# Last batch step: attention run in two query halves, with the output stages of the first half overlapped with the second

A Trainium2 kernel in raw Bass, reviewed for correctness before it was run.

## The reference

~~~python
import numpy as np
import jax
import jax.numpy as jnp
def _softmax(x, axis=-1):
    return jax.nn.softmax(x, axis=axis)
def _gelu(x):
    return jax.nn.gelu(x, approximate=True)
def _silu(x):
    return jax.nn.silu(x)
def _sigmoid(x):
    return jax.nn.sigmoid(x)
def _layernorm(x, axis=-1, eps=1e-05):
    m = jnp.mean(x, axis=axis, keepdims=True)
    v = jnp.var(x, axis=axis, keepdims=True)
    return (x - m) / jnp.sqrt(v + eps)
def _scatter_add(tgt, idx, src, axis=0):
    return tgt.at[idx].add(src)
def _segment_sum(src, seg, n):
    return jax.ops.segment_sum(src, seg, n)
kernel_name = 'mk_adaln_ffn_d1_seqx_r4_5651e8'
def setup_inputs(seed: int=0):
    np.random.seed(seed)
    _w = jnp.asarray
    def _rec_inputs():
        import jax
        import jax.numpy as jnp
        _rk = jax.random.key(seed)
        x = 7.22e-05 + 1 * jax.random.normal(jax.random.fold_in(_rk, 1), (8, 512, 256), jnp.float32)
        _lenS = 512 - jax.random.randint(jax.random.fold_in(_rk, 7), (8,), 0, max(1, 512 // 4) + 1, jnp.int32)
        _lenS2 = 512 - jax.random.randint(jax.random.fold_in(_rk, 8), (8,), 0, max(1, 512 // 4) + 1, jnp.int32)
        cond_2048 = 0.997298 + 0.498944 * jax.random.normal(jax.random.fold_in(_rk, 11), (8, 512), jnp.float32)
        return (x, cond_2048)
    x, cond_2048 = _rec_inputs()
    def _L0_cond_setup():
        import jax, jax.numpy as jnp
        import numpy as np
        EPS_IN = 1e-05
        EPS_DM = 1e-08
        def _dcoef(weight, style):
            return jax.lax.rsqrt(jnp.einsum('oi,bi->bo', jnp.square(weight), jnp.square(style)) + EPS_DM)
        key = jax.random.key(seed)
        ks = jax.random.split(key, 7)
        B, S, H = (8, 256, 256)
        lim = 1.0 / np.sqrt(H)
        u = lambda k, shp: jax.random.uniform(k, shp, jnp.float32, -lim, lim)
        return {'x': jax.random.normal(ks[0], (B, S, H), jnp.float32), 'q_weight': u(ks[1], (H, H)), 'k_weight': u(ks[2], (H, H)), 'v_weight': u(ks[3], (H, H)), 'w_weight': u(ks[4], (H, H)), 'u_weight': u(ks[5], (H, H)), 'styles': jax.random.normal(ks[6], (B, 2 * H), jnp.float32) * 0.5 + 1.0, 'num_heads': 16}
    _L0_cond_all = _L0_cond_setup()
    _L0_cond_in = {k: v for k, v in _L0_cond_all.items() if k in ('q_weight', 'k_weight', 'v_weight', 'w_weight', 'u_weight')}
    del _L0_cond_all
    def _L0_ffn_setup():
        import jax, jax.numpy as jnp
        import numpy as np
        INT8_MAX = 127.0
        def _absmax_scale(x, axes):
            amax = jnp.max(jnp.abs(x), axis=axes, keepdims=True)
            return jnp.maximum(amax, 1e-12) / INT8_MAX
        key = jax.random.key(seed)
        k1, k2 = jax.random.split(key)
        lhs = jax.random.normal(k1, (4, 2048, 256), dtype=jnp.float32)
        rhs = jax.random.normal(k2, (256, 256), dtype=jnp.float32)
        return {'lhs': lhs, 'rhs': rhs}
    _L0_ffn_all = _L0_ffn_setup()
    _L0_ffn_in = {k: v for k, v in _L0_ffn_all.items() if k in ('rhs',)}
    del _L0_ffn_all
    return {'x': x, 'cond_2048': cond_2048, 'L0_cond_q_weight': _L0_cond_in['q_weight'], 'L0_cond_k_weight': _L0_cond_in['k_weight'], 'L0_cond_v_weight': _L0_cond_in['v_weight'], 'L0_cond_w_weight': _L0_cond_in['w_weight'], 'L0_cond_u_weight': _L0_cond_in['u_weight'], 'L0_ffn_rhs': _L0_ffn_in['rhs']}
def reference(x, cond_2048, L0_cond_q_weight, L0_cond_k_weight, L0_cond_v_weight, L0_cond_w_weight, L0_cond_u_weight, L0_ffn_rhs):
    import jax
    import jax.numpy as jnp
    def _L0_cond_ref(x, q_weight, k_weight, v_weight, w_weight, u_weight, styles, num_heads):
        import jax, jax.numpy as jnp
        import numpy as np
        EPS_IN = 1e-05
        EPS_DM = 1e-08
        def _dcoef(weight, style):
            return jax.lax.rsqrt(jnp.einsum('oi,bi->bo', jnp.square(weight), jnp.square(style)) + EPS_DM)
        B, S, H = x.shape
        nh = num_heads
        d = H // nh
        scale = jnp.asarray(d, x.dtype) ** (-0.5)
        s1 = styles[:, :H]
        s2 = styles[:, H:]
        x = x * s1[:, None, :]
        mu = jnp.mean(x, axis=-1, keepdims=True)
        var = jnp.mean(jnp.square(x - mu), axis=-1, keepdims=True)
        x = (x - mu) * jax.lax.rsqrt(var + EPS_IN)
        q_dc = _dcoef(q_weight, s1)
        k_dc = _dcoef(k_weight, s1)
        v_dc = _dcoef(v_weight, s1)
        w_dc = _dcoef(w_weight, s2)
        u_dc = _dcoef(u_weight, s2)
        def heads(t):
            return t.reshape(B, S, nh, d).transpose(0, 2, 1, 3)
        q = heads(jnp.einsum('bsh,oh->bso', x, q_weight) * q_dc[:, None, :])
        k = heads(jnp.einsum('bsh,oh->bso', x, k_weight) * k_dc[:, None, :])
        v_flat = jnp.einsum('bsh,oh->bso', x, v_weight) * v_dc[:, None, :] * s2[:, None, :]
        skip = v_flat
        v = heads(v_flat)
        attn = jnp.einsum('bhqd,bhkd->bhqk', q, k) * scale
        attn = jax.nn.softmax(attn, axis=-1)
        out = jnp.einsum('bhqk,bhkd->bhqd', attn, v).transpose(0, 2, 1, 3).reshape(B, S, H)
        out = jnp.einsum('bsh,oh->bso', out, w_weight) * w_dc[:, None, :]
        skip = jnp.einsum('bsh,oh->bso', skip, u_weight) * u_dc[:, None, :]
        return out + skip
    def _L0_ffn_ref(lhs, rhs):
        import jax, jax.numpy as jnp
        import numpy as np
        INT8_MAX = 127.0
        def _absmax_scale(x, axes):
            amax = jnp.max(jnp.abs(x), axis=axes, keepdims=True)
            return jnp.maximum(amax, 1e-12) / INT8_MAX
        lhs_scale = _absmax_scale(lhs, (2,))
        rhs_scale = _absmax_scale(rhs, (0,))
        q_lhs = jnp.clip(jnp.round(lhs / lhs_scale), -INT8_MAX, INT8_MAX).astype(jnp.int8)
        q_rhs = jnp.clip(jnp.round(rhs / rhs_scale), -INT8_MAX, INT8_MAX).astype(jnp.int8)
        acc = jax.lax.dot_general(q_lhs, q_rhs, (((2,), (0,)), ((), ())), preferred_element_type=jnp.int32)
        return acc.astype(jnp.float32) * lhs_scale * rhs_scale
    x = x + _L0_ffn_ref(_L0_cond_ref(x, L0_cond_q_weight, L0_cond_k_weight, L0_cond_v_weight, L0_cond_w_weight, L0_cond_u_weight, cond_2048, 16), L0_ffn_rhs)
    return x
_drawn_inputs = setup_inputs
def setup_inputs(seed=0):
    import zlib
    import numpy as np
    out = dict(_drawn_inputs(seed))
    spreads = {}
    factors = {}
    for name, (base, spread) in spreads.items():
        noise = np.random.default_rng([zlib.crc32(name.encode()), seed]).standard_normal(out[name].shape)
        drawn = base * np.exp(spread * noise) if base else spread * noise
        out[name] = jnp.asarray(drawn.astype(out[name].dtype))
    for name, factor in factors.items():
        out[name] = (out[name] * factor).astype(out[name].dtype)
    return out
~~~

## The kernel before

This version passed the check below.

Parts that the change does not touch are left out, as marked.

~~~python
from contextlib import ExitStack
import concourse.bass as bass
from concourse import mybir
F32 = mybir.dt.float32
F32R = mybir.dt.float32r
BF16 = mybir.dt.bfloat16
I32 = mybir.dt.int32
ALU = mybir.AluOpType
ACT = mybir.ActivationFunctionType
AX = mybir.AxisListType
P = 128
INT8_MAX = 127.0
BF16_ONES = 0x803F80 / 2.0 ** 23
MAGIC = 1.5 * 2.0 ** 23
EPS_NORM, EPS_DEMOD, EPS_AMAX = 1e-5, 1e-8, 1e-12
SAFE_SCORE = 60.0
Q_PARTS = (0, 0, 0, 1, 1, 2)
K_PARTS = (2, 0, 1, 1, 0, 0)
UPPER_BITS = -4096
PART_PRODUCTS = ((0, 0), (0, 1), (1, 0))
WQ, WK, WV, WW, WU = range(5)
class Tally:
# ... lines 23 to 32 left out
def adaln_ffn_kernel(nc, x, cond, wq, wk, wv, ww, wu, rhs, out):
    B, S, H = x.shape
    NH, D = 16, H // 16
    KT = S // P
    HC = H // P
    G = NH // 4
    HG = P // D
    NB = len(Q_PARTS)
    BIAS = NB * D
    ROWS = BIAS + 3
    DV = 32
    ROUNDS = G * KT
    UNITS = 2 * ROUNDS
    SETUP_USES, ROW_USES, RHS_USES, A_USES, Z_USES = 7, 2, 3, 12, 12
    STEP_USES = A_USES + Z_USES
    NW = 3
    M_USES = NH * KT + 1
    STACK = 2 * NB * 16
    no_shift_dram = nc.dram_tensor("no_shift_dram", (3, NH, S), BF16).ap()
    rows_dram = nc.dram_tensor("rows_dram", (B, 3, H), F32).ap()
    ctx = ExitStack()
    with ctx:
        def sb(name, shape, dt=F32):
            return ctx.enter_context(nc.sbuf_tensor(name, shape, dt))
        def sem(name):
            return ctx.enter_context(nc.semaphore(name))
# ... lines 59 to 129 left out
        scores = ctx.enter_context(nc.psum_tensor("scores", [P, 4, S], F32))
        o_acc = ctx.enter_context(nc.psum_tensor("o_acc", [P, S], F32))
        work = ctx.enter_context(nc.psum_tensor("work", [P, NW, S], F32))
# ... lines 133 to 155 left out
        FULL = ([("on", q) for q in range(KT)] + [("ot", i) for i in range(2)] + [("xt", c) for c in range(HC)]
                + [("rows", n) for n in range(ROW_USES)] + [("rhs", n) for n in range(RHS_USES)]
                + [("y", 0), ("y", 1), ("q", 0), ("k", 0), ("q", 1), ("fold", 0), ("k", 1), ("v", 0), ("bound", 0)]
                + [("v", k) for k in range(1, KT)] + [("yqt", i) for i in range(2)] + [("ffn", 0), ("ffn", 1)])
        A_KINDS = ("xt", "fold", "q", "k", "bound", "v")
        assert len(FULL) == STEP_USES + ROW_USES + RHS_USES
        def uses(has_a, has_z, prologue=False):
            def kept(kind):
                own = {"rows": prologue, "rhs": not prologue and not has_z}
                return own[kind] if kind in own else has_a if kind in A_KINDS else has_z
            return {u: n for n, u in enumerate([u for u in FULL if kept(u[0])])}
        def uses_before(t):
            return t * STEP_USES + (FIRST_STEP + A_USES + RHS_USES - STEP_USES)
        FIRST_STEP = SETUP_USES + A_USES + ROW_USES
        PAIRS = (B - 2) // 2
        def run_steps(eng, step, tally=None, per_turn=0):
            step(None, 0, has_a=True, has_z=False, base=SETUP_USES, bank=SETUP_USES, prologue=True)
            step(0, 0, has_a=True, has_z=False, base=FIRST_STEP, bank=FIRST_STEP)
            with eng.Fori(0, PAIRS) as pair:
                if tally is not None:
                    tally.loop(pair, per_turn)
                for odd in range(2):
                    t = pair * 2 + (1 + odd)
                    step(t, (1 + odd) % 2, has_a=True, has_z=True, base=uses_before(t), bank=uses_before(1 + odd))
            if tally is not None:
                tally.end_loop(PAIRS)
            step(B - 1, (B - 1) % 2, has_a=False, has_z=True, base=uses_before(B - 1), bank=uses_before(B - 1))
        LAST_Z = uses_before(B - 1) + Z_USES
        block = ctx.enter_context(nc.Block())
        @block.sync
        def _(sp):
            def load_x(a):
                sp.dma_start(x_sb[:, :, :], x[a].rearrange("(k p) h -> p k h", p=P)).then_inc(x_loaded, 16)
                sp.dma_start(rows[:, 0, :], cond[a, 0:H].partition_broadcast(P)).then_inc(style_loaded, 16)
            def load_rows(a):
                sp.dma_start(rows[:, 1:4, :], rows_dram[a].partition_broadcast(P)).then_inc(rows_loaded, 16)
            sp.sem_inc(res_added, 2)
            for m, w in ((WQ, wq), (WV, wv), (WU, wu)):
                sp.dma_start(w_nat[:, m, :, :], w.rearrange("(c p) i -> p c i", p=P)).then_inc(w_loaded[m], 16)
            load_x(0)
            sp.dma_start(wv_nat[:, :, :], wv.rearrange("(c p) i -> p c i", p=P)).then_inc(wv_loaded, 16)
# ... lines 197 to 203 left out
            def wait(semaphore, value):
                sp.wait_ge(semaphore, value)
                sp.sem_inc(spare, 1)
            def step(t, par, has_a, has_z, base, bank, prologue=False):
                a = 0 if prologue else t + 1
                pa = 0 if prologue else 1 - par
                if has_a:
                    if not prologue:
                        wait(v_ready, a * KT)
                        wait(wd_ready, a)
                        if has_z:
# ... lines 215 to 221 left out
                if has_a:
                    if not prologue and not (isinstance(t, int) and t == 0):
                        wait(exp_done, t * UNITS)
                    for n in range(4):
                        if n == (2 if prologue else 3):
                            wait(flag_ready, a + 1)
                            small = sp.value_load(flag[0:1, 0:1], min_val=0, max_val=1)
                            with sp.If(small == 1):
                                sp.dma_start(q_stack[BIAS:ROWS, pa, :, :], no_shift_dram[:, :, :]
                                             ).then_inc(shift_loaded, 48)
                            sp.nop()
                        g, is_k = n // 2, n % 2
                        stack, which = (k_stack, K_PARTS) if is_k else (q_stack, Q_PARTS)
                        for part, part_ready in enumerate((hi_ready, mid_ready, low_ready)):
                            wait(part_ready, a * 4 + (n + 1))
                            for j in range(NB):
                                if which[j] == part:
                                    sp.dma_start(stack[j * D:(j + 1) * D, pa, g * HG:(g + 1) * HG, :],
                                                 parts[:, n, part, :]).then_inc(stack_loaded[g], 16)
                    with sp.If(small == 0):
                        wait(shift_ready, a + 1)
                        for j in range(3):
                            sp.dma_start(q_stack[BIAS + j:BIAS + j + 1, pa, :, :], shift[:, j, :]
                                         ).then_inc(shift_loaded, 16)
                    sp.nop()
            run_steps(sp, step)
# ... lines 248 to 256 left out
        def _(pool):
# ... lines 258 to 265 left out
            nc.gpsimd.dma_start(no_shift_dram.rearrange("j h t -> h j t"), no_shift.bitcast(BF16)
                                ).then_inc(pool_stored, 16)
            nc.gpsimd.memset(v_aug[:, :, :, :, :], 1.0).then_inc(ones_ready, 1)
            pool.wait_ge(ones_ready, 2)
            nc.gpsimd.memset(k_stack[BIAS:ROWS, :, :, :].rearrange("p b h t -> p (b h t)").bitcast(F32),
                             BF16_ONES).then_inc(ones_ready, 1)
            pool.wait_ge(pool_setup, 2)
            pool.wait_ge(ones_ready, 3)
            def step(t, par, has_a, has_z, base, bank, prologue=False):
                at = uses(has_a, has_z, prologue)
                a = 0 if prologue else t + 1
                pa = 0 if prologue else 1 - par
                if has_a:
# ... lines 279 to 298 left out
                    if has_z:
                        pool.wait_ge(work_ready, base + (at[("y", 1)] + 1))
                    pool.wait_ge(rows_loaded, a * 16 + 16)
                    for c in range(HC):
# ... lines 303 to 321 left out
        def _(act):
            act.dma_start(cond_nat, cond[:, :]).then_inc(cond_loaded, 16)
            for m, w in ((WK, wk), (WW, ww)):
                act.dma_start(w_nat[:, m, :, :], w.rearrange("(c p) i -> p c i", p=P)).then_inc(w_loaded[m], 16)
            act.dma_start(rhs_nat[:, :, :], rhs.rearrange("(c p) o -> p c o", p=P)).then_inc(rhs_loaded, 16)
            for m in range(5):
                act.wait_ge(wt_ready, m + 1)
                nc.scalar.activation(w_sq[:, m, :, :], w_t[m], ACT.Square).then_inc(w_sq_ready, 1)
            act.wait_ge(demod_summed, 1)
            nc.scalar.activation(demod[:, :, :], demod_sum[:, :, :], ACT.Sqrt).then_inc(root_ready, 1)
            def high_part(a, n, base, bank, at, prologue):
                use = at[("k" if n % 2 else "q", n // 2)]
                act.wait_ge(work_ready, base + (use + 1))
                if n % 2 == 0:
                    act.wait_ge(col_ready, a + 1)
                if not prologue:
                    act.wait_ge(stack_loaded[n // 2], a * STACK)
                scale = col_now[:, n // 2:n // 2 + 1] if n % 2 == 0 else 1.0
                nc.scalar.activation(parts[:, n, 0, :], work[:, (bank + use) % NW, :], ACT.Copy,
                                     scale=scale).then_inc(hi_ready, 1)
            def save_o(t, g):
                act.wait_ge(pv_done, t * ROUNDS + KT * (g + 1))
                nc.scalar.activation(o_t[:, g, :], o_acc[:, :], ACT.Copy).then_inc(o_saved, 1)
            def step(t, par, has_a, has_z, base, bank, prologue=False):
                at = uses(has_a, has_z, prologue)
                if prologue:
                    for n in range(4):
                        high_part(0, n, base, bank, at, True)
                    return
                for r in range(ROUNDS):
                    for u in (2 * r, 2 * r + 1):
                        act.wait_ge(st_ready, t * UNITS + (u + 1))
                        if u % 2 == 0 and (r >= 2 or has_z):
                            act.wait_ge(pv_done, t * ROUNDS + (r - 1))
                        pair = 2 * (u % 2)
                        nc.scalar.activation(probs[:, r % 2, pair:pair + 2, :], scores[:, pair:pair + 2, :],
                                             ACT.Exp).then_inc(exp_done, 1)
                    if r % KT == 0 and r > 0:
                        save_o(t, r // KT - 1)
                    if r == 0 and has_z:
                        save_o(t - 1, G - 1)
                    if has_a and 7 <= r <= 10:
                        high_part(t + 1, r - 7, base, bank, at, False)
            run_steps(act, step)
            save_o(B - 1, G - 1)
        @block.vector
        def _(dve):
            chain = Tally(dve_step)
            def link(instruction):
                instruction.then_inc(dve_step, 1)
                chain.count += 1
                dve.wait_ge(dve_step, chain.value())
            def use_wait(n):
                dve.wait_ge(work_ready, n + 1)
            def bank_of(n):
                return work[:, n % NW, :]
            def split(hi, lo, value):
                top = upper[:, :] if len(hi.shape) == 2 else upper[:, :].rearrange("p (c o) -> p c o", c=HC)
                link(nc.vector.tensor_scalar(top.bitcast(I32), value.bitcast(I32), UPPER_BITS, None, ALU.bitwise_and))
                nc.vector.tensor_copy(hi, top)
# ... lines 382 to 469 left out
            dve.wait_ge(ones_ready, 3)
            def step(t, par, has_a, has_z, base, bank, prologue=False):
                at = uses(has_a, has_z, prologue)
                a = 0 if prologue else t + 1
                pa = 0 if prologue else 1 - par
                pz = 1 - par
                def ready(kind, n):
                    use = at[(kind, n)]
                    dve.wait_ge(work_ready, base + (use + 1))
                    return work[:, (bank + use) % NW, :]
                def v_and_skip(k):
# ... lines 481 to 483 left out
                    nc.vector.tensor_tensor(skip[:, pa, k, :], both[:, H:2 * H], rows[:, 3, :], ALU.mult
                                            ).then_inc(v_ready, 1)
                    dve.wait_ge(v_ready, a * KT + (k + 1))
                    dve.sem_inc(work_freed, 1)
                if has_a and not prologue:
# ... lines 489 to 507 left out
                if has_a:
# ... lines 509 to 543 left out
                    if not prologue:
                        dve.wait_ge(m_ready, a * M_USES)
                        dve.wait_ge(shift_loaded, a * 48)
                    nc.vector.tensor_scalar(flag[:, :], bound[:, :], SAFE_SCORE * SAFE_SCORE, None, ALU.is_le
                                            ).then_inc(flag_ready, 1)
# ... lines 549 to 555 left out
            def row_shift(a):
# ... lines 557 to 561 left out
                with dve.Else():
                    for k in range(KT):
                        for h in range(NH):
                            n = k * NH + h
                            dve.wait_ge(m_ready, a * M_USES + (n + 1))
                            nc.vector.reduce_max(row_max[:, k, h:h + 1], work[:, n % NW, :], AX.X).then_inc(m_freed, 1)
                    dve.wait_ge(m_ready, a * M_USES + M_USES)
                    m_t = work[0:NH, 0, :]
                    nc.vector.tensor_scalar(shift[:, 0, :], m_t, -1.0, None, ALU.mult)
                    dve.drain()
                    nc.vector.scalar_tensor_tensor(shift_rest[:, :], m_t, -1.0, shift[:, 0, :], ALU.mult, ALU.subtract)
                    dve.drain()
                    nc.vector.tensor_copy(shift[:, 1, :], shift_rest[:, :])
                    dve.drain()
                    nc.vector.tensor_tensor(shift[:, 2, :], shift_rest[:, :], shift[:, 1, :], ALU.subtract
                                            ).then_inc(m_freed, 1)
                    dve.wait_ge(m_freed, a * M_USES + M_USES)
                    dve.sem_inc(spare, 1)
                dve.sem_inc(shift_ready, 1)
            def z_normalise(ready):
                for q in range(KT):
                    o = ready("on", q).rearrange("p (h e) -> p h e", e=DV)
                    link(nc.vector.reciprocal(inv_den[:, q, :], o[:, :, D]))
                    link(nc.vector.tensor_tensor(o_nat[:, q, :].rearrange("p (h d) -> p h d", d=D), o[:, :, 0:D],
                                                 inv_den[:, q, :].unsqueeze(2).broadcast_to([P, NH, D]), ALU.mult))
                    dve.sem_inc(on_ready, 1)
                    dve.sem_inc(work_freed, 1)
            def z_features(ready):
                for i in range(2):
                    link(nc.vector.tensor_copy(o_t2[:, :, 2 * i * P:2 * (i + 1) * P],
                                               ready("ot", i).rearrange("p (c t) -> p c t", c=HC)))
                    dve.sem_inc(ot_ready, 1)
                    dve.sem_inc(work_freed, 1)
            def z_quantise(ready, pz):
                for i in range(2):
                    two = slice(2 * i, 2 * i + 2)
                    y = y_q[:, two, :]
                    link(nc.vector.tensor_tensor(y, ready("y", i).rearrange("p (k o) -> p k o", k=2),
                                                 skip[:, pz, two, :], ALU.add))
                    dve.sem_inc(work_freed, 1)
                    link(nc.vector.tensor_reduce(amax[:, two], y, AX.X, ALU.max, apply_absolute_value=True))
                    link(nc.vector.tensor_scalar(y_scale[:, two], amax[:, two], EPS_AMAX, 1.0 / INT8_MAX,
                                                 ALU.max, ALU.mult))
                    link(nc.vector.reciprocal(y_inv[:, two], y_scale[:, two]))
                    for k in range(2):
                        last = nc.vector.tensor_scalar(y_q[:, 2 * i + k, :], y[:, k, :],
                                                       y_inv[:, 2 * i + k:2 * i + k + 1], -INT8_MAX,
                                                       ALU.mult, ALU.max)
                    link(last)
                    nc.vector.tensor_scalar(y_q[:, two, :], y_q[:, two, :], INT8_MAX, MAGIC, ALU.min, ALU.add
                                            ).then_inc(yq_ready, 1)
            def z_product(z, ready):
                for i in range(2):
                    link(nc.vector.tensor_scalar(y_qt[:, :, 2 * i * P:2 * (i + 1) * P],
                                                 ready("yqt", i).rearrange("p (c t) -> p c t", c=HC), MAGIC, None,
                                                 ALU.subtract))
                    dve.sem_inc(yqt_ready, 1)
                    dve.sem_inc(work_freed, 1)
                dve.wait_ge(pool_stored, z * 16 + 16)
                for i in range(2):
                    bank = ready("ffn", i)
                    for k in range(2):
                        q = 2 * i + k
                        last = nc.vector.scalar_tensor_tensor(res[:, q, :], bank[:, k * H:(k + 1) * H],
                                                              y_scale[:, q:q + 1], rhs_scale_row[:, :],
                                                              ALU.mult, ALU.mult)
                    link(last)
                    dve.sem_inc(work_freed, 1)
                    dve.sem_inc(res_ready, 1)
            run_steps(dve, step, chain, DVE_LINKS)
            at = uses(False, True)
            def ready(kind, n):
                use = at[(kind, n)]
                dve.wait_ge(work_ready, LAST_Z + use + 1)
                return work[:, (LAST_Z + use) % NW, :]
            z_normalise(ready)
            z_features(ready)
            z_quantise(ready, (B - 1) % 2)
            z_product(B - 1, ready)
        @block.tensor
        def _(pe):
            def transpose(dst, src, rows=P):
                return nc.tensor.transpose(dst, src, ident[0:rows, 0:rows])
            def claim(n):
                if n >= NW:
                    pe.wait_ge(work_freed, n - NW + 1)
                return work[:, n % NW, :]
            pe.wait_ge(const_ready, 2)
            pe.wait_ge(cond_loaded, 16)
            bank = claim(0)
            for c in range(2 * HC):
                last = transpose(bank[:, c * B:(c + 1) * B], cond_nat[:, c * P:(c + 1) * P], rows=B)
            last.then_inc(work_ready, 1)
            for m in range(5):
                pe.wait_ge(w_loaded[m], 16)
                bank = claim(1 + m)
                for oc in range(HC):
                    for c in range(HC):
                        last = transpose(bank[:, c * H + oc * P:c * H + (oc + 1) * P],
                                         w_nat[:, m, oc, c * P:(c + 1) * P])
                last.then_inc(work_ready, 1)
            bank = claim(6)
            for m in range(5):
                pe.wait_ge(w_sq_ready, m + 1)
                style = 0 if m <= WV else HC
                for g in range(HC):
                    for c in range(HC):
                        last = nc.tensor.matmul(bank[:, (m * HC + g) * B:(m * HC + g + 1) * B],
                                                w_sq[:, m, c, g * P:(g + 1) * P], cond_sq[:, style + c, :],
                                                start=(c == 0), stop=(c == HC - 1))
            last.then_inc(work_ready, 1)
            def keep_clock():
                for _ in range(4):
                    nc.tensor.matmul(scores[:, 0, 0:P], ones[:, :], ident[:, :], start=True, stop=True)
            def step(t, par, has_a, has_z, base, bank, prologue=False):
                at = uses(has_a, has_z, prologue)
                a = 0 if prologue else t + 1
                pa = 0 if prologue else 1 - par
                def claimed(kind, n):
                    use = at[(kind, n)]
                    pe.wait_ge(work_freed, base + (use - NW + 1))
                    return work[:, (bank + use) % NW, :]
                fills = {}
                if has_z:
                    fills |= z_fills(t - 1, 1 - par, claimed)
                if has_a:
                    fills |= a_fills(a, pa, claimed, base + (at[("v", KT - 1)] + 1))
                if prologue:
                    demodulation_rows(claimed, fills)
                    for r in sorted(fills):
                        fills[r]()
                    return
                if not has_z:
                    fills[2] = fills.pop(4)
                    fills |= right_operand_fills(claimed)
                for r in range(ROUNDS):
                    scores_of(t, par, r, has_z)
                    if r > 0:
                        values_of(t, par, r - 1, has_z)
                    elif has_z:
                        values_of(t - 1, 1 - par, ROUNDS - 1, True)
                    if r in fills:
                        fills[r]()
            def demodulation_rows(claimed, fills):
                fills.pop(4)()
                pe.wait_ge(demod_ready, 1)
                for n, ms in enumerate(((WV, WW), (WU,))):
                    bank = claimed("rows", n)
                    for i, m in enumerate(ms):
                        for g in range(HC):
                            last = transpose(bank[0:B, i * H + g * P:i * H + (g + 1) * P], demod[:, m * HC + g, :])
                    last.then_inc(work_ready, 1)
                keep_clock()
            def right_operand_fills(claimed):
                def features_on_free():
                    pe.wait_ge(rhs_loaded, 16)
                    bank = claimed("rhs", 0)
                    for kc in range(HC):
                        for c in range(HC):
                            last = transpose(bank[:, c * H + kc * P:c * H + (kc + 1) * P],
                                             rhs_nat[:, kc, c * P:(c + 1) * P])
                    last.then_inc(work_ready, 1)
                def rounded_back():
                    pe.wait_ge(rhs_ready, 1)
                    bank = claimed("rhs", 1)
                    for c in range(HC):
                        for kc in range(HC):
                            last = transpose(bank[:, kc * H + c * P:kc * H + (c + 1) * P],
                                             rhs_t[:, c, kc * P:(kc + 1) * P])
                    last.then_inc(work_ready, 1)
                    bank = claimed("rhs", 2)
                    for c in range(HC):
                        last = nc.tensor.matmul(bank[:, c * P:(c + 1) * P], ones[:, :], rhs_diag[:, c, :],
                                                start=True, stop=True)
                    last.then_inc(work_ready, 1)
                return {3: features_on_free, 5: rounded_back}
            def scores_of(t, par, r, later):
                g, kt = r // KT, r % KT
                if r == 0:
                    pe.wait_ge(shift_loaded, t * 48 + 48)
                if r % (ROUNDS // HC) == 0:
                    pe.wait_ge(stack_loaded[r // (ROUNDS // HC)], t * STACK + STACK)
                for u in (2 * r, 2 * r + 1):
                    if later or u >= 2:
                        pe.wait_ge(exp_done, t * UNITS + (u - 1))
                    for i in range(2):
                        j = 2 * (u % 2) + i
                        h = 4 * g + j
                        last = nc.tensor.matmul(scores[:, j, :], k_stack[0:ROWS, par, h, kt * P:(kt + 1) * P],
                                                q_stack[0:ROWS, par, h, :], start=True, stop=True)
                    last.then_inc(st_ready, 1)
            def values_of(t, par, r, later):
                g, kt = r // KT, r % KT
                if r == 0:
                    pe.wait_ge(v_ready, t * KT + KT)
                if kt == 0 and (later or g > 0):
                    pe.wait_ge(o_saved, t * G + g)
                pe.wait_ge(exp_done, t * UNITS + 2 * (r + 1))
                for j in range(4):
                    last = nc.tensor.matmul(o_acc[DV * j:DV * (j + 1), :], v_aug[:, par, kt, 4 * g + j, :],
                                            probs[:, r % 2, j, :], start=(kt == 0), stop=(kt == KT - 1))
                last.then_inc(pv_done, 1)
            def a_fills(a, pa, claimed, uses_done):
                def x_transposed():
                    pe.wait_ge(xn_ready, a + 1)
                    for c in range(HC):
                        bank = claimed("xt", c)
                        for k in range(KT):
                            last = transpose(bank[:, k * P:(k + 1) * P], x_sb[:, k, c * P:(c + 1) * P])
                        last.then_inc(work_ready, 1)
                def projected(kind, g):
                    if kind == "q" and g == 0:
                        pe.wait_ge(xt_ready, a * 2 + 2)
                    bank = claimed(kind, g)
                    m = WQ if kind == "q" else WK
                    operands = [(qk_w[:, i, m, c, g * P:(g + 1) * P], x_t[:, j, c, :])
                                for c in range(HC) for i, j in PART_PRODUCTS]
                    for n, (lhs, right) in enumerate(operands):
                        last = nc.tensor.matmul(bank, lhs, right, start=(n == 0), stop=(n == len(operands) - 1))
                    last.then_inc(work_ready, 1)
                def skip_matrix():
                    pe.wait_ge(wvs_ready, a + 1)
                    bank = claimed("fold", 0)
                    for hc in range(HC):
                        for c in range(HC):
                            last = nc.tensor.matmul(bank[:, hc * H:(hc + 1) * H], wv_scaled[:, c, hc * P:(hc + 1) * P],
                                                    w_t[WU][:, c, :], start=(c == 0), stop=(c == HC - 1))
                    last.then_inc(work_ready, 1)
                def values(k, done=True):
                    if k == 0:
                        pe.wait_ge(fold_ready, a + 1)
# ... lines 793 to 797 left out
                    if done:
                        last.then_inc(work_ready, 1)
                def norms_and_values():
                    pe.wait_ge(squares_ready, a + 1)
# ... lines 802 to 808 left out
                    last = transpose(norms[0:1, 0:P], norm_max[:, :])
                    last.then_inc(work_ready, 2)
                def values_and_maxima():
                    values(2)
# ... lines 813 to 817 left out
            def row_maxima(a, pa, uses_done):
# ... lines 819 to 823 left out
                with pe.Else():
                    pe.wait_ge(work_freed, uses_done)
                    for g in range(HC):
                        pe.wait_ge(stack_loaded[g], a * STACK + STACK)
                    for k in range(KT):
                        for h in range(NH):
                            n = k * NH + h
                            if n >= NW:
                                pe.wait_ge(m_freed, a * M_USES + (n - NW + 1))
                            nc.tensor.matmul(work[:, n % NW, :], q_stack[0:BIAS, pa, h, k * P:(k + 1) * P],
                                             k_stack[0:BIAS, pa, h, :], start=True, stop=True).then_inc(m_ready, 1)
                    pe.wait_ge(m_freed, a * M_USES + (M_USES - 1))
                    for k in range(KT):
                        last = transpose(work[0:NH, 0, k * P:(k + 1) * P], row_max[:, k, :])
                    last.then_inc(m_ready, 1)
                    pe.wait_ge(m_freed, a * M_USES + M_USES)
                pe.nop()
            def z_fills(z, pz, claimed):
                def transpose_pair(bank, src, i):
                    for c in range(HC):
                        for k in range(2):
                            last = transpose(bank[:, (2 * c + k) * P:(2 * c + k + 1) * P],
                                             src[:, 2 * i + k, c * P:(c + 1) * P])
                    last.then_inc(work_ready, 1)
                def to_natural(q):
                    if q == 0:
                        pe.wait_ge(o_saved, z * G + G)
                    bank = claimed("on", q)
                    for g in range(G):
                        last = transpose(bank[:, g * P:(g + 1) * P], o_t[:, g, q * P:(q + 1) * P])
                    last.then_inc(work_ready, 1)
                def to_features():
                    for i in range(2):
                        pe.wait_ge(on_ready, z * KT + 2 * (i + 1))
                        transpose_pair(claimed("ot", i), o_nat, i)
                def projected(i):
                    pe.wait_ge(ot_ready, z * 2 + (i + 1))
                    if i == 0:
                        pe.wait_ge(wd_ready, z + 1)
                    bank = claimed("y", i)
                    for k in range(2):
                        tok = slice((2 * i + k) * P, (2 * i + k + 1) * P)
                        operands = [(o_t2[:, c, tok], w_demod[:, pz, c, :]) for c in range(HC)]
                        for n, (lhs, right) in enumerate(operands):
                            last = nc.tensor.matmul(bank[:, k * H:(k + 1) * H], lhs, right, start=(n == 0),
                                                    stop=(n == len(operands) - 1))
                    last.then_inc(work_ready, 1)
                def quantised_transposed():
                    for i in range(2):
                        pe.wait_ge(yq_ready, z * 2 + (i + 1))
                        transpose_pair(claimed("yqt", i), y_q, i)
                def int_product(i):
                    pe.wait_ge(yqt_ready, z * 2 + (i + 1))
                    bank = claimed("ffn", i)
                    for k in range(2):
                        tok = slice((2 * i + k) * P, (2 * i + k + 1) * P)
                        for c in range(HC):
                            last = nc.tensor.matmul(bank[:, k * H:(k + 1) * H], y_qt[:, c, tok], rhs_q[:, c, :],
                                                    start=(c == 0), stop=(c == HC - 1))
                    last.then_inc(work_ready, 1)
                def pair(f, i, j):
                    def both():
                        f(i)
                        f(j)
                    return both
                return {1: pair(to_natural, 0, 1), 2: pair(to_natural, 2, 3), 3: to_features,
                        5: lambda: projected(0), 6: lambda: projected(1), 14: quantised_transposed,
                        15: pair(int_product, 0, 1)}
            run_steps(pe, step)
            values_of(B - 1, (B - 1) % 2, ROUNDS - 1, True)
            at = uses(False, True)
            fills = z_fills(B - 1, (B - 1) % 2, lambda kind, n: claim(LAST_Z + at[(kind, n)]))
            for r in sorted(fills):
                fills[r]()
DVE_LINKS = 80
_INS = ['x', 'cond_2048', 'L0_cond_q_weight', 'L0_cond_k_weight', 'L0_cond_v_weight', 'L0_cond_w_weight',
        'L0_cond_u_weight', 'L0_ffn_rhs']
def kernel(**inputs):
    import numpy as _np
    import concourse.bacc as _bacc
    from concourse import mybir as _mybir
    from concourse.bass_utils import run_bass_kernel_spmd as _run
    nc = _bacc.Bacc("TRN2", target_bir_lowering=False, num_devices=1)
    arrays, args = {}, []
    for name in _INS:
        a = _np.ascontiguousarray(inputs[name])
        arrays[f"in_{name}_dram"] = a
        args.append(nc.dram_tensor(f"in_{name}_dram", a.shape, _mybir.dt.from_np(a.dtype), kind="ExternalInput").ap())
    shape = inputs['x'].shape
    o = nc.dram_tensor("out_0_dram", shape, _mybir.dt.float32, kind="ExternalOutput").ap()
    adaln_ffn_kernel(nc, *args, o)
    r = _run(nc, [arrays], core_ids=[0])
    return r.results[0]["out_0_dram"]
~~~

## The change

The last batch element has no next element to prepare, so its output stages used to run as a serial tail after attention. The change splits that step into two halves of 256 queries. Each of 32 windows packs four heads into two score banks, and the attention output alternates between the two column halves of `o_acc`, so one half can be saved while the other accumulates. The natural, feature, projection, quantise and product stages of queries 0..255 are then issued inside windows 18 to 28, which leaves only the second half after the loop.

~~~diff
--- before.py
+++ after.py
@@ -180,8 +180,11 @@
             if tally is not None:
                 tally.end_loop(PAIRS)
             step(B - 1, (B - 1) % 2, has_a=False, has_z=True, base=uses_before(B - 1), bank=uses_before(B - 1))
         LAST_Z = uses_before(B - 1) + Z_USES
+        LAST_AT = {use: LAST_Z + n for n, use in enumerate(
+            use for i in range(2)
+            for use in (("on", 2 * i), ("on", 2 * i + 1), ("ot", i), ("y", i), ("yqt", i), ("ffn", i)))}
         block = ctx.enter_context(nc.Block())
         @block.sync
         def _(sp):
             def load_x(a):
@@ -347,8 +350,11 @@
                 if prologue:
                     for n in range(4):
                         high_part(0, n, base, bank, at, True)
                     return
+                if not has_a:
+                    last_step(t)
+                    return
                 for r in range(ROUNDS):
                     for u in (2 * r, 2 * r + 1):
                         act.wait_ge(st_ready, t * UNITS + (u + 1))
                         if u % 2 == 0 and (r >= 2 or has_z):
@@ -361,10 +367,25 @@
                     if r == 0 and has_z:
                         save_o(t - 1, G - 1)
                     if has_a and 7 <= r <= 10:
                         high_part(t + 1, r - 7, base, bank, at, False)
+            def save_half(n):
+                half_q, g = n // G, n % G
+                act.wait_ge(pv_done, (B - 1) * ROUNDS + KT * (n + 1))
+                nc.scalar.activation(o_t[:, g, half_q * S // 2:(half_q + 1) * S // 2],
+                                     o_acc[:, (n % 2) * S // 2:(n % 2 + 1) * S // 2], ACT.Copy).then_inc(o_saved, 1)
+            def last_step(t):
+                for w in range(2 * ROUNDS):
+                    act.wait_ge(st_ready, t * UNITS + (w + 1))
+                    act.wait_ge(pv_done, t * ROUNDS + (w - 1))
+                    nc.scalar.activation(probs[:, w % 2, 0:2, :], scores[:, 2 * (w % 2):2 * (w % 2) + 2, :],
+                                         ACT.Exp).then_inc(exp_done, 1)
+                    if w == 0:
+                        save_o(t - 1, G - 1)
+                    elif w % KT == 0:
+                        save_half(w // KT - 1)
             run_steps(act, step)
-            save_o(B - 1, G - 1)
+            save_half(2 * G - 1)
         @block.vector
         def _(dve):
             chain = Tally(dve_step)
             def link(instruction):
@@ -577,24 +598,24 @@
                                             ).then_inc(m_freed, 1)
                     dve.wait_ge(m_freed, a * M_USES + M_USES)
                     dve.sem_inc(spare, 1)
                 dve.sem_inc(shift_ready, 1)
-            def z_normalise(ready):
-                for q in range(KT):
+            def z_normalise(ready, tiles=range(KT)):
+                for q in tiles:
                     o = ready("on", q).rearrange("p (h e) -> p h e", e=DV)
                     link(nc.vector.reciprocal(inv_den[:, q, :], o[:, :, D]))
                     link(nc.vector.tensor_tensor(o_nat[:, q, :].rearrange("p (h d) -> p h d", d=D), o[:, :, 0:D],
                                                  inv_den[:, q, :].unsqueeze(2).broadcast_to([P, NH, D]), ALU.mult))
                     dve.sem_inc(on_ready, 1)
                     dve.sem_inc(work_freed, 1)
-            def z_features(ready):
-                for i in range(2):
+            def z_features(ready, pairs=(0, 1)):
+                for i in pairs:
                     link(nc.vector.tensor_copy(o_t2[:, :, 2 * i * P:2 * (i + 1) * P],
                                                ready("ot", i).rearrange("p (c t) -> p c t", c=HC)))
                     dve.sem_inc(ot_ready, 1)
                     dve.sem_inc(work_freed, 1)
-            def z_quantise(ready, pz):
-                for i in range(2):
+            def z_quantise(ready, pz, pairs=(0, 1)):
+                for i in pairs:
                     two = slice(2 * i, 2 * i + 2)
                     y = y_q[:, two, :]
                     link(nc.vector.tensor_tensor(y, ready("y", i).rearrange("p (k o) -> p k o", k=2),
                                                  skip[:, pz, two, :], ALU.add))
@@ -609,17 +630,17 @@
                                                        ALU.mult, ALU.max)
                     link(last)
                     nc.vector.tensor_scalar(y_q[:, two, :], y_q[:, two, :], INT8_MAX, MAGIC, ALU.min, ALU.add
                                             ).then_inc(yq_ready, 1)
-            def z_product(z, ready):
-                for i in range(2):
+            def z_product(z, ready, pairs=(0, 1)):
+                for i in pairs:
                     link(nc.vector.tensor_scalar(y_qt[:, :, 2 * i * P:2 * (i + 1) * P],
                                                  ready("yqt", i).rearrange("p (c t) -> p c t", c=HC), MAGIC, None,
                                                  ALU.subtract))
                     dve.sem_inc(yqt_ready, 1)
                     dve.sem_inc(work_freed, 1)
                 dve.wait_ge(pool_stored, z * 16 + 16)
-                for i in range(2):
+                for i in pairs:
                     bank = ready("ffn", i)
                     for k in range(2):
                         q = 2 * i + k
                         last = nc.vector.scalar_tensor_tensor(res[:, q, :], bank[:, k * H:(k + 1) * H],
@@ -628,17 +649,16 @@
                     link(last)
                     dve.sem_inc(work_freed, 1)
                     dve.sem_inc(res_ready, 1)
             run_steps(dve, step, chain, DVE_LINKS)
-            at = uses(False, True)
             def ready(kind, n):
-                use = at[(kind, n)]
-                dve.wait_ge(work_ready, LAST_Z + use + 1)
-                return work[:, (LAST_Z + use) % NW, :]
-            z_normalise(ready)
-            z_features(ready)
-            z_quantise(ready, (B - 1) % 2)
-            z_product(B - 1, ready)
+                dve.wait_ge(work_ready, LAST_AT[(kind, n)] + 1)
+                return work[:, LAST_AT[(kind, n)] % NW, :]
+            for i in range(2):
+                z_normalise(ready, (2 * i, 2 * i + 1))
+                z_features(ready, (i,))
+                z_quantise(ready, (B - 1) % 2, (i,))
+                z_product(B - 1, ready, (i,))
         @block.tensor
         def _(pe):
             def transpose(dst, src, rows=P):
                 return nc.tensor.transpose(dst, src, ident[0:rows, 0:rows])
@@ -689,8 +709,11 @@
                 if prologue:
                     demodulation_rows(claimed, fills)
                     for r in sorted(fills):
                         fills[r]()
+                    return
+                if not has_a:
+                    last_step(t, par, claimed)
                     return
                 if not has_z:
                     fills[2] = fills.pop(4)
                     fills |= right_operand_fills(claimed)
@@ -760,8 +783,59 @@
                 for j in range(4):
                     last = nc.tensor.matmul(o_acc[DV * j:DV * (j + 1), :], v_aug[:, par, kt, 4 * g + j, :],
                                             probs[:, r % 2, j, :], start=(kt == 0), stop=(kt == KT - 1))
                 last.then_inc(pv_done, 1)
+            def last_step(t, par, claimed):
+                to_natural, to_features, projected, quantised_transposed, int_product = z_stages(
+                    t - 1, 1 - par, claimed)
+                first = last_z(0)
+                fills = {1: lambda: [to_natural(0), to_natural(1)], 2: lambda: [to_natural(2), to_natural(3)],
+                         4: lambda: [to_features(0), to_features(1)], 6: lambda: projected(0),
+                         8: lambda: projected(1), 11: lambda: [quantised_transposed(0), quantised_transposed(1)],
+                         13: lambda: [int_product(0), int_product(1)],
+                         18: first[0], 20: first[1], 22: first[2], 26: first[3], 28: first[4]}
+                for w in range(2 * ROUNDS):
+                    half_scores(t, par, w)
+                    if w > 0:
+                        half_values(t, par, w - 1)
+                    else:
+                        values_of(t - 1, 1 - par, ROUNDS - 1, True)
+                    if w in fills:
+                        fills[w]()
+            def half_scores(t, par, w):
+                half_q, g, kt = w // ROUNDS, w % ROUNDS // KT, w % KT
+                if w == 0:
+                    pe.wait_ge(shift_loaded, t * 48 + 48)
+                    for n in range(HC):
+                        pe.wait_ge(stack_loaded[n], t * STACK + STACK)
+                pe.wait_ge(exp_done, t * UNITS + (w - 1))
+                for j in range(4):
+                    h = 4 * g + j
+                    last = nc.tensor.matmul(scores[:, 2 * (w % 2) + j // 2, j % 2 * S // 2:(j % 2 + 1) * S // 2],
+                                            k_stack[0:ROWS, par, h, kt * P:(kt + 1) * P],
+                                            q_stack[0:ROWS, par, h, half_q * S // 2:(half_q + 1) * S // 2],
+                                            start=True, stop=True)
+                last.then_inc(st_ready, 1)
+            def half_values(t, par, w):
+                n, g, kt = w // KT, w % ROUNDS // KT, w % KT
+                if w == 0:
+                    pe.wait_ge(v_ready, t * KT + KT)
+                if kt == 0:
+                    pe.wait_ge(o_saved, t * G + max(n - 1, 0))
+                pe.wait_ge(exp_done, t * UNITS + (w + 1))
+                for j in range(4):
+                    last = nc.tensor.matmul(o_acc[DV * j:DV * (j + 1), (n % 2) * S // 2:(n % 2 + 1) * S // 2],
+                                            v_aug[:, par, kt, 4 * g + j, :],
+                                            probs[:, w % 2, j // 2, j % 2 * S // 2:(j % 2 + 1) * S // 2],
+                                            start=(kt == 0), stop=(kt == KT - 1))
+                last.then_inc(pv_done, 1)
+            def last_z(i):
+                def claimed(kind, n):
+                    return claim(LAST_AT[(kind, n)])
+                to_natural, to_features, projected, quantised_transposed, int_product = z_stages(
+                    B - 1, (B - 1) % 2, claimed)
+                return [lambda: [to_natural(2 * i), to_natural(2 * i + 1)], lambda: to_features(i),
+                        lambda: projected(i), lambda: quantised_transposed(i), lambda: int_product(i)]
             def a_fills(a, pa, claimed, uses_done):
                 def x_transposed():
                     pe.wait_ge(xn_ready, a + 1)
                     for c in range(HC):
@@ -838,8 +912,14 @@
                     last.then_inc(m_ready, 1)
                     pe.wait_ge(m_freed, a * M_USES + M_USES)
                 pe.nop()
             def z_fills(z, pz, claimed):
+                to_natural, to_features, projected, quantised_transposed, int_product = z_stages(z, pz, claimed)
+                return {1: lambda: [to_natural(0), to_natural(1)], 2: lambda: [to_natural(2), to_natural(3)],
+                        3: lambda: [to_features(0), to_features(1)], 5: lambda: projected(0), 6: lambda: projected(1),
+                        14: lambda: [quantised_transposed(0), quantised_transposed(1)],
+                        15: lambda: [int_product(0), int_product(1)]}
+            def z_stages(z, pz, claimed):
                 def transpose_pair(bank, src, i):
                     for c in range(HC):
                         for k in range(2):
                             last = transpose(bank[:, (2 * c + k) * P:(2 * c + k + 1) * P],
@@ -847,16 +927,17 @@
                     last.then_inc(work_ready, 1)
                 def to_natural(q):
                     if q == 0:
                         pe.wait_ge(o_saved, z * G + G)
+                    elif q == 2 and isinstance(z, int) and z == B - 1:
+                        pe.wait_ge(o_saved, z * G + 2 * G)
                     bank = claimed("on", q)
                     for g in range(G):
                         last = transpose(bank[:, g * P:(g + 1) * P], o_t[:, g, q * P:(q + 1) * P])
                     last.then_inc(work_ready, 1)
-                def to_features():
-                    for i in range(2):
-                        pe.wait_ge(on_ready, z * KT + 2 * (i + 1))
-                        transpose_pair(claimed("ot", i), o_nat, i)
+                def to_features(i):
+                    pe.wait_ge(on_ready, z * KT + 2 * (i + 1))
+                    transpose_pair(claimed("ot", i), o_nat, i)
                 def projected(i):
                     pe.wait_ge(ot_ready, z * 2 + (i + 1))
                     if i == 0:
                         pe.wait_ge(wd_ready, z + 1)
@@ -867,12 +948,11 @@
                         for n, (lhs, right) in enumerate(operands):
                             last = nc.tensor.matmul(bank[:, k * H:(k + 1) * H], lhs, right, start=(n == 0),
                                                     stop=(n == len(operands) - 1))
                     last.then_inc(work_ready, 1)
-                def quantised_transposed():
-                    for i in range(2):
-                        pe.wait_ge(yq_ready, z * 2 + (i + 1))
-                        transpose_pair(claimed("yqt", i), y_q, i)
+                def quantised_transposed(i):
+                    pe.wait_ge(yq_ready, z * 2 + (i + 1))
+                    transpose_pair(claimed("yqt", i), y_q, i)
                 def int_product(i):
                     pe.wait_ge(yqt_ready, z * 2 + (i + 1))
                     bank = claimed("ffn", i)
                     for k in range(2):
@@ -880,22 +960,13 @@
                         for c in range(HC):
                             last = nc.tensor.matmul(bank[:, k * H:(k + 1) * H], y_qt[:, c, tok], rhs_q[:, c, :],
                                                     start=(c == 0), stop=(c == HC - 1))
                     last.then_inc(work_ready, 1)
-                def pair(f, i, j):
-                    def both():
-                        f(i)
-                        f(j)
-                    return both
-                return {1: pair(to_natural, 0, 1), 2: pair(to_natural, 2, 3), 3: to_features,
-                        5: lambda: projected(0), 6: lambda: projected(1), 14: quantised_transposed,
-                        15: pair(int_product, 0, 1)}
+                return to_natural, to_features, projected, quantised_transposed, int_product
             run_steps(pe, step)
-            values_of(B - 1, (B - 1) % 2, ROUNDS - 1, True)
-            at = uses(False, True)
-            fills = z_fills(B - 1, (B - 1) % 2, lambda kind, n: claim(LAST_Z + at[(kind, n)]))
-            for r in sorted(fills):
-                fills[r]()
+            half_values(B - 1, (B - 1) % 2, 2 * ROUNDS - 1)
+            for stage in last_z(1):
+                stage()
 DVE_LINKS = 80
 _INS = ['x', 'cond_2048', 'L0_cond_q_weight', 'L0_cond_k_weight', 'L0_cond_v_weight', 'L0_cond_w_weight',
         'L0_cond_u_weight', 'L0_ffn_rhs']
 def kernel(**inputs):
~~~

## The check

The check is the build for the chip, then a run in the instruction-level simulator with its race detector on. The run must end, and the outputs must be finite and agree with the reference within bounds. The ways it can end:

A. it passes
B. a data race: two accesses to the same memory (SBUF, PSUM or DRAM) that nothing orders, a PSUM bank conflict among them
C. a semaphore race: a wait that different increments can meet, or an increment or clear that is not ordered with a wait and can change what the wait sees
D. deadlock or hang: instructions wait on each other for ever, whether the build finds the cycle, the simulator stops, or the run times out
E. NaN or inf turns up in an output or on the way
F. wrong values: finite, but they differ from the reference by more than the check allows
G. a read of memory that was never written or still holds another tile's data, or an access out of bounds
H. the build refuses the kernel: no space, an operand or instruction that the hardware rules do not allow, or a check of the builder such as low-precision accumulation
I. the chip stops the program with an error

## The review, before the run

Constants: B=8, S=512, KT=4, G=4, ROUNDS=16, UNITS=32, NW=3. The new path runs only at t=7.

**`o_acc` (one PSUM bank, 512 fp32).** This place deserves the least trust. Group n = w//4 accumulates into columns `(n % 2) * S // 2` onward, and `save_half(n)` reads those columns on the Scalar engine. The Tensor engine opens group n after `pe.wait_ge(o_saved, t * G + max(n - 1, 0))`. That covers saves 0..n-2, so a column half is never overwritten before it is saved. It does not cover save n-1, which reads the other half of the same bank.

Window 4 shows the overlap:
- The Scalar engine issues Exp(4), then `save_half(0)`, which waits for `pv_done` ≥ 112+4 and reads columns 0..255 on all partitions.
- The Tensor engine reaches `half_values(4)` with n=1. It needs `o_saved` ≥ 28, already met by `save_o(6, 3)`, and `exp_done` ≥ 224+5, met by Exp(4).
- It then writes columns 256..511 in all four quadrants.

Both are released by the same Exp(4), and neither waits for the other. The same happens at each of the seven group boundaries.

The Trainium skill's PSUM page says that different engines touching one bank and quadrant at once collide even at disjoint columns. The old `values_of` waited `t * G + g`, which kept the whole bank exclusive. The safe wait here would be `t * G + n`.

**Accumulation bits.** `start=(kt == 0)` clears bits over the whole bank, but only in the 32-partition quadrant that the matmul writes. In each quadrant the groups run one after another, so no open group loses its bits, and saved data is not erased. Safe.

**`scores`.** Window w uses banks 2(w%2) and 2(w%2)+1. `half_scores` waits `exp_done` ≥ 32t+w-1, so Exp(w-2) is finished. At w=0 this is 223, which covers unit 30 of step 6, the last reader of banks 0 and 1. Whole banks alternate, so there is no conflict.

**`probs`.** Exp(w) waits `pv_done` ≥ 112+w-1, so values w-2 are done. At w=0 and w=1 this covers rounds 14 and 15 of step 6. The packing `j // 2`, `j % 2` agrees between scores and values.

**`o_t`.** `save_half(0)` follows values of window 3, which the Tensor engine issues after the transposes of z=6 in windows 1 and 2. For z=7, q=0 waits `o_saved` ≥ 32 and q=2 waits 36, matching four and eight half saves. Safe.

**Work banks.** `uses_before(7)` is 180 and `LAST_Z` is 192. `LAST_AT` gives on0,on1,ot0,y0,yqt0,ffn0, then the same for the second half. The Tensor engine's windows 18,20,22,26,28 and tail follow that order, and so does the Vector loop. Claims (`n - NW + 1`) and ready waits use the same numbers.

**Vector buffers.** `o_nat`, `o_t2`, `y_q`, `y_qt` and `y_scale` are split by disjoint slices. Reuse from z=6 is ordered by the later PSUM result that the Vector engine already awaited. `res` still waits `pool_stored` ≥ 128.

**Counts and progress.** `st_ready` and `exp_done` still gain 32. `pv_done` gains 32, which only the new waits expect, ending at 144 for `save_half(7)`. `o_saved` ends at 36. Each semaphore waited on here keeps its producer engine. Windows 0 to 5 and 16 to 18 trace without a cycle: `save_half(3)` needs values 15, issued in window 16, before the window 18 wait.

**Shapes and numerics.** Output slices are 256 columns inside one bank, and the shifts and softmax arithmetic are unchanged. No unwritten `probs` column is read.

The remaining question is whether the detector judges PSUM by bank or by bytes. By bytes alone, this change looks clean.

A 0.18, B 0.74, C 0.02, D 0.02, E 0.005, F 0.015, G 0.01, H 0.005, I 0.005

Forecast: B.

## The result

The version failed with a data race.

~~~text
PsumBankConflict: PSUM bank conflict (core 0): PE WRITE(o_acc) and the earlier Activation READ(o_acc) both use PSUM bank 4, partitions 0-31, and nothing orders them: the earlier instruction is Activation instruction #300 and engine PE is only synchronized with Activation instructions through #299. Two engines may not access one 2048-byte PSUM bank within the same 32-partition quadrant at the same time, reads included and whether or not their bytes overlap (here partitions 0-127 on Activation and 0-31 on PE): the bank is one single-ported RAM per partition and the hardware does not arbitrate. On trn2 the NEFF runs to completion and NRT reports TRAINIUM_NC_ERROR_TYPE_PSUM_COLLISION (NRT_EXEC_COMPLETED_WITH_ERR, code 1004), a colliding read can return corrupted data and a colliding Activation or DVE write is mostly dropped; measured for every pairing of a PE write, an Activation read or write and a DVE read or write in one block, clean across quadrants and across banks. Order the two with a semaphore wait, or put them on different banks. (neuron-cc's scheduler fences such pairs, in a pass concourse does not run; Tile serializes the accesses to each PSUM bank.)
Prior Instruction I-1317 : ACT Activation wait:S[pv_done]>=116 out=[dt.float32@o_t_set:[[2048, 128], [1, 256]]] in=[dt.float32@o_acc_set:[[512, 128], [1, 256]], 0, 1, 0] func=ActivationFunctionType.Copy  update:S[o_saved]++1
Current Instruction I-5910 :  PE Matmult wait:S[exp_done]>=229 out=[dt.float32@o_acc_set+256:[[512, 32], [1, 256]]] in=[dt.float32@probs_set:[[4096, 128], [1, 256]], dt.float32@v_aug_set+2176:[[4096, 128], [1, 32]]] start_tensor_calc=True stop_tensor_calc=False tile_size=(128, 32) tile_position=(0, 0) 
~~~

## The repair

A later version passed the same check. Against the failing version:

~~~diff
--- before.py
+++ after.py
@@ -814,19 +814,19 @@
                                             k_stack[0:ROWS, par, h, kt * P:(kt + 1) * P],
                                             q_stack[0:ROWS, par, h, half_q * S // 2:(half_q + 1) * S // 2],
                                             start=True, stop=True)
                 last.then_inc(st_ready, 1)
             def half_values(t, par, w):
                 n, g, kt = w // KT, w % ROUNDS // KT, w % KT
                 if w == 0:
                     pe.wait_ge(v_ready, t * KT + KT)
                 if kt == 0:
-                    pe.wait_ge(o_saved, t * G + max(n - 1, 0))
+                    pe.wait_ge(o_saved, t * G + n)
                 pe.wait_ge(exp_done, t * UNITS + (w + 1))
                 for j in range(4):
                     last = nc.tensor.matmul(o_acc[DV * j:DV * (j + 1), (n % 2) * S // 2:(n % 2 + 1) * S // 2],
                                             v_aug[:, par, kt, 4 * g + j, :],
                                             probs[:, w % 2, j // 2, j % 2 * S // 2:(j % 2 + 1) * S // 2],
                                             start=(kt == 0), stop=(kt == KT - 1))
                 last.then_inc(pv_done, 1)
             def last_z(i):
                 def claimed(kind, n):
~~~

## Why

The fault is one wait in `half_values`, `pe.wait_ge(o_saved, t * G + max(n - 1, 0))`, together with the placing of both column halves in one PSUM bank.

`o_acc` is `[P, S]` in fp32 with S = 512, so it fills one 2 KiB bank per partition. The change puts group n = w // 4 in columns `(n % 2) * S // 2` onward. `save_half(n)` reads those columns back on the Scalar engine. The wait lets group n start once save n-2 is done. That protects the bytes of the column half being reused. It does not keep group n's writes apart from save n-1, which reads the other half of the same bank.

The tool's two instructions can be placed by arithmetic. The step is t = 7.

- **Prior instruction.** It waits for `pv_done` >= 116, which is 7·16 + 4·(0+1). That is `save_half(0)`, reading 256 columns from offset 0.
- **Current instruction.** It waits for `exp_done` >= 229, which is 7·32 + 5, so w = 4, n = 1, kt = 0. Its output is `o_acc_set+256`, and `start_tensor_calc=True` fits `start=(kt == 0)`. Partitions 0-31 give j = 0.

On the Scalar engine `last_step` issues the Exp of window 4 and then `save_half(0)`. Counting the four DMA starts and every activation of the program in issue order puts that Exp at 299 and the save at 300, the numbers in the message.

The Tensor engine's waits at this point reach only as far as 299. `exp_done` >= 229 is met by the Exp of window 4. `o_saved` >= 7·4 + 0 = 28 is met by `save_o(6, 3)`, issued at window 0. Nothing makes the matmul wait for instruction 300.

The repair changes that single line to `pe.wait_ge(o_saved, t * G + n)`. At n = 1 it asks for 29, which only `save_half(0)` can supply. In general 28 + n means saves 0..n-1 are complete. The other direction was already ordered: `save_half(n)` waits for `pv_done` >= 112 + 4(n+1), the last matmul of group n. The bank therefore has one user at a time.

This is a cure and not a silencing, because the semaphore is raised by the reading activation itself. It restores the rule of the old `values_of`, which waited for `t * G + g`. At n = 0 both forms ask for 28.

The new wait closes no cycle. `save_half(n-1)` needs the Exp of window 4n and the values of window 4n-1. The Tensor engine issues both the scores and those values before `half_values` of window 4n, and the repaired version passed.

The repair leaves the rest of the change alone: the window loop, `LAST_AT`, `z_stages` and the split Vector stages. The alternating columns remain, but they no longer let a save overlap the next group. A second bank would have allowed that, but `scores` takes four banks, `o_acc` one and `work` three, which is all eight.

The tool reported only the first conflict. The same arithmetic gives one at each boundary n = 1 to 7 and in the other three quadrants, but the failing run does not show those. It also does not show whether the failing version's values would have agreed with the reference.

## On a chip

Yes, when the read and the matmul overlap in time: the Trainium skill's PSUM page reports that a TensorE write and a ScalarE access to one bank and 32-partition quadrant raise the collision error even at disjoint columns, with the run ending in status 1004 and the colliding read mostly returning wrong data. That could put wrong attention outputs into `o_t`. This rests on that page and the tool message; this kernel was not run on a chip.

## The review in hindsight

The review was right and named the line, the pair of engines and the window. The deciding step was to ask which saves the wait covers ("That covers saves 0..n-2 ... It does not cover save n-1, which reads the other half of the same bank") and then to judge the pair by bank and not by column. Working window 4 with numbers gave `save_half(0)` against `half_values(4)` with `exp_done` >= 229, exactly the pair in the message. The wait it proposed, `t * G + n`, is the one in the repair.

One sentence is loose: "Both are released by the same Exp(4)". The save follows that Exp in issue order but is also held by `pv_done` >= 116, which the values of window 3 supply. The conclusion stands, since neither of the two waits for the other.

The doubt left open, whether the detector judges PSUM by bank or by bytes, is settled by the message: "reads included and whether or not their bytes overlap".

## What to carry to other kernels

When one PSUM accumulator is split into column halves for double buffering, check whether the halves share a 2 KiB bank. If they do, then within one 32-partition quadrant a matmul into one half and another engine's read of the other half still need a semaphore between them.
For each wait that guards such a buffer, write out which numbered read the value covers, and test it against the read just before the new write as well as the one that last used the same bytes.
To overlap evacuation with accumulation, use different banks, and count first whether any of the eight is free.
